# A change to a kernel

A Trainium2 kernel in Tile for eight cores. Each change is traced through the code before it is run; then its result is given, and at the end why.

## The inputs

From the reference program:

~~~python
kernel_name = 'mk_metaformer_d1_conv_nchw512_r4_e4b340'
~~~

The reference program's inputs, by name, type and shape, before any split over the cores:

~~~text
x: bfloat16 [16, 128, 32, 32]
L0_conv_Wq: bfloat16 [8, 128, 16]
L0_conv_Wk: bfloat16 [8, 128, 16]
L0_conv_Wv: bfloat16 [8, 128, 16]
L0_conv_Wproj: bfloat16 [128, 128]
L0_conv_bproj: bfloat16 [128]
L0_ffn_w_gating: bfloat16 [128, 16]
L0_ffn_w1: bfloat16 [16, 128, 512]
L0_ffn_w2: bfloat16 [16, 512, 128]
~~~

## The kernel

This version passes the check below. Lines that stand in the diff are not repeated here, as marked.

~~~python
import numpy as np
import concourse.bass as bass
from concourse import mybir
F32 = mybir.dt.float32
BF = mybir.dt.bfloat16
U32 = mybir.dt.uint32
ALU = mybir.AluOpType
ACTF = mybir.ActivationFunctionType
AX = mybir.AxisListType
def input_shard_spec():
    return {"x": (("core_a", "core_b", "hbm"), None, None, None)}
def _consts():
    import ml_dtypes
    k = np.arange(128)
    ident = np.eye(128)
    upper = (k[:, None] < k[None, :]).astype(np.float32)
    ones = np.ones((128, 128))
    sel = (k[:, None] == 32 * (k[None, :] // 32) + 16).astype(np.float32)
    iota = np.tile(np.arange(256)[None, :], (128, 1))
    cb = np.concatenate([ident, upper, ones, sel, iota], axis=1).astype(ml_dtypes.bfloat16)
    ebase = np.tile(256.0 * np.arange(16)[None, :], (128, 1))
    kb = (k % 32 == 16).astype(np.float32)[:, None]
    mhalf = np.full((128, 8), -0.5)
    cf = np.concatenate([ebase, kb, mhalf], axis=1).astype(np.float32)
    return cb, cf
def kernel(tc, ins, outs):
    nc = tc.nc
    out = outs[0]
    x = ins["x"]
    cbn, cfn = _consts()
    cb_d = nc.inline_tensor(cbn, name="cbn")
    cf_d = nc.inline_tensor(cfn, name="cfn")
    from contextlib import ExitStack
    with ExitStack() as es:
        cp = es.enter_context(tc.sbuf_pool(name="const", bufs=1))
        bp = es.enter_context(tc.sbuf_pool(name="batch", bufs=2))
        pp = es.enter_context(tc.sbuf_pool(name="pexp", bufs=6))
        wp = es.enter_context(tc.sbuf_pool(name="work", bufs=2))
# ... lines 39 to 45 stand in the diff
        wst = cp.tile([128, 3, 8, 16], BF, name="wst")
        wqk = cp.tile([128, 2, 8, 32], BF, name="wqk")
        wpr = cp.tile([128, 2, 128], BF, name="wpr")
        wgb = cp.tile([128, 16], BF, name="wgb")
# ... lines 50 to 56 stand in the diff
            nc.sync.dma_start(out=X[0][:, hh * 512:(hh + 1) * 512], in_=x[0].rearrange("c h w -> c (h w)")[:, hh * 512:(hh + 1) * 512])
        nc.scalar.dma_start(out=cb[:], in_=cb_d[:])
        for i, n in enumerate(("L0_conv_Wq", "L0_conv_Wk", "L0_conv_Wv")):
            (nc.scalar, nc.sync, nc.sync)[i].dma_start(out=wst[:, i], in_=ins[n].rearrange("h c d -> c h d"))
        nc.scalar.dma_start(out=cf[:], in_=cf_d[:])
        nc.sync.dma_start(out=X[1][:], in_=x[1].rearrange("c h w -> c (h w)"))
        nc.sync.dma_start(out=wgb[:], in_=ins["L0_ffn_w_gating"][:, :])
        for hg in range(2):
            for h in range(4):
                r = (hg * 4 + h) * 16
                nc.sync.dma_start(out=wpr[32 * h:32 * h + 16, hg, :], in_=ins["L0_conv_Wproj"][r:r + 16, :])
        nc.sync.dma_start(out=wpr[16:17, 0, :], in_=ins["L0_conv_bproj"][None, :])
        ident, upper, ones, sel, iota = (cb[:, 0:128], cb[:, 128:256], cb[:, 256:384], cb[:, 384:512], cb[:, 512:768])
        ebase, kb, mhalf = cf[:, 0:16], cf[:, 16:17], cf[:, 17:25]
        nc.gpsimd.tensor_copy(wqk[:, :, :, 0:16], wst[:, 0:2])
        nc.gpsimd.tensor_copy(wgf[:], wgb[:])
        nc.scalar.preload_act_table_set("natural_log_exp_and_others")
        def late_loads(after):
            for hh in range(2):
                d = nc.sync.dma_start(out=w1[:, hh * 8:hh * 8 + 8], in_=ins["L0_ffn_w1"][hh * 8:hh * 8 + 8].rearrange("e d h -> d e h"))
                tc.add_manual_dep(d.ins, after.ins.name, mybir.DependencyInfo(mybir.DependencyClass.Sync, mybir.DependencyReason.DATA), reason="late")
            for hh in range(2):
                d = nc.sync.dma_start(out=w2[:, hh * 8:hh * 8 + 8], in_=ins["L0_ffn_w2"][hh * 8:hh * 8 + 8].rearrange("e (p t) d -> p e t d", t=4))
                tc.add_manual_dep(d.ins, after.ins.name, mybir.DependencyInfo(mybir.DependencyClass.Sync, mybir.DependencyReason.DATA), reason="late")
        vaug = []
        for b in range(2):
            va = bp.tile([128, 8, 8, 32], BF, name="vaug")
            (nc.vector if b == 0 else nc.gpsimd).memset(va[:, :, :, 16:32], 1.0)
# ... lines 85 to 106 stand in the diff
                nc.scalar.activation(out=rs[:], in_=rs[:], func=ACTF.Exp, scale=-0.5)
            else:
# ... lines 109 to 161 stand in the diff
                x1c[b] = bp.tile([128, 1024], F32, name="x1c")
                tn[b] = bp.tile([128, 8, 128], BF, name="tn")
                lg[b] = bp.tile([128, 8, 16], F32, name="lg")
                mv2[b] = bp.tile([128, 8, 2], F32, name="mv2")
# ... lines 166 to 272 stand in the diff
                xi_d = xi_ds[b]
                scs = []
                for k in range(2):
# ... lines 276 to 297 stand in the diff
                        for i in range(2):
                            e = ep * 2 + i
                            v.tensor_scalar(out=C[:, j, i, :], in0=iota, scalar1=pc[:, j, e:e + 1], scalar2=gs[:, j, e:e + 1], op0=ALU.is_equal, op1=ALU.mult)
                    ps = mtile([128, 512], F32)
# ... lines 302 to 356 stand in the diff
        zbig = pp.tile([128, 16, 128], BF, name="zbig", bufs=1)
        nc.gpsimd.memset(zbig[:], 0.0)
        xi_ds, eo_ds = {}, {}
        for b in range(2):
            eo_ds[b] = dp.tile([4224, 128], BF, name="eo%d" % b)
            nc.sync.dma_start(out=eo_ds[b][4096:4224, :], in_=zbig[:, 0, :])
        xi_ds[0] = dp.tile([4096, 128], BF, name="xi0")
# ... lines 364 to 372 stand in the diff
        O = {}
        def emit_S(g):
            ps = psS.tile([128, 2, 512], F32, name="s")
            for i, (b, t, hg, s, h) in enumerate(groups[g]):
                nc.tensor.matmul(ps[:, i, :], lhsT=kT[b][32 * h:32 * h + 32, hg, s * 128:(s + 1) * 128], rhs=qT[b][32 * h:32 * h + 32, hg, t * 512:(t + 1) * 512], start=True, stop=True)
            n = len(groups[g])
            p = pp.tile([128, 2, 512], BF, name="P")
            a = nc.scalar.activation(out=p[:, 0:n, :], in_=ps[:, 0:n, :], func=ACTF.Exp)
            if g == 4:
                late_loads(a)
            P[g] = p
        def emit_AV(g):
            p = P.pop(g)
            for i, (b, t, hg, s, h) in enumerate(groups[g]):
                if s == 0 and h == 0:
                    O[b, t, hg] = psO.tile([128, 512], F32, name="o")
                o = O[b, t, hg]
                nc.tensor.matmul(o[32 * h:32 * h + 32, :], lhsT=vaug[b][:, s, hg * 4 + h, :], rhs=p[:, i, :], start=(s == 0), stop=(s == 7))
# ... lines 391 to 411 stand in the diff
            emit_S(0)
            emit_S(1)
            emit_S(2)
            for g in range(0, ng, 2):
                if g > 0:
                    emit_S(g + 2) if g + 2 < ng else None
                if g + 3 < ng:
                    emit_S(g + 3)
# ... lines 420 to 434 stand in the diff
~~~

## The check

Each version is built for the chip and then run in the instruction-level simulator with its race detector on. The run must end, and the outputs must be finite and agree with the reference within bounds. A version can fail by a data race, a semaphore race, a deadlock, NaN or inf, wrong values, a read of memory that it has not written, or a refusal by the build. The simulator fills memory that was never written with NaN and refuses most reads of bytes that still belong to an earlier tile. Tile gives a tile its slot at its first write; tiles of one tag take their slots in the order in which the code first writes them, while other ready work may be reordered; a deadlock over slots is found when the kernel is built. The race detector takes semaphore waits and drains, with what follows from them, as order. Queue order serves between TensorE's matmuls and transposes, except in the row-tile case below; on another engine it does not order a compute instruction's write after an earlier compute instruction's read, whatever the distance. It also counts as data races, when nothing orders them, two engines on one PSUM bank and 32-partition quadrant, reads included; two matmuls from different row tiles of one tiling mode into one bank and quadrant; and two Pool instructions in which different Q7 cores both read or both write the same 16 partitions, the cores being counted from each operand's start partition. A wait on an engine's compute instruction covers its earlier compute instructions. Most reads of SBUF or PSUM bytes last written under another tensor's name are refused, padding included.

## Change 1, to the kernel above

~~~diff
--- before.py
+++ after.py
@@ -39,7 +39,7 @@
         dp = es.enter_context(tc.tile_pool(name="dram", bufs=1, space=bass.MemoryType.DRAM))
         psS = es.enter_context(tc.psum_pool(name="psS", bufs=3))
         psO = es.enter_context(tc.psum_pool(name="psO", bufs=1))
-        psM = es.enter_context(tc.psum_pool(name="psM", bufs=1))
+        psM = es.enter_context(tc.psum_pool(name="psM", bufs=2))
         X = [bp.tile([128, 1024], BF, name="X") for _ in range(2)]
         cb = cp.tile([128, 768], BF, name="cb")
         cf = cp.tile([128, 25], F32, name="cf")
@@ -50,7 +50,7 @@
         w1 = cp.tile([128, 16, 512], BF, name="w1")
         w2 = cp.tile([128, 16, 4, 128], BF, name="w2")
         wgf = cp.tile([128, 16], F32, name="wgf")
-        wsum = cp.tile([128, 16], F32, name="wsum")
+        wgc = cp.tile([128, 16], F32, name="wgc")
         nc.gpsimd.memset(wqk[:], 0.0)
         nc.gpsimd.memset(wpr[:], 0.0)
         for hh in range(2):
@@ -85,22 +85,23 @@
             vaug.append(va)
         wide = [True]
         def mtile(shape, dt):
+            n = 1
+            for v in shape[1:]:
+                n *= v
             if wide[0]:
-                n = 1
-                for v in shape[1:]:
-                    n *= v
                 t = psS.tile([128, 2048 if dt == BF else 1024], dt, name="s")
-                ap = t[:, 0:n]
-                if len(shape) == 3:
-                    ap = ap.rearrange("p (a b) -> p a b", a=shape[1])
-                elif len(shape) == 4:
-                    ap = ap.rearrange("p (a b c) -> p a b c", a=shape[1], b=shape[2])
-                return ap
-            return psM.tile(shape, dt, name="m")[:]
+            else:
+                t = psM.tile([128, 512 if dt == BF else 256], dt, name="m")
+            ap = t[:, 0:n]
+            if len(shape) == 3:
+                ap = ap.rearrange("p (a b) -> p a b", a=shape[1])
+            elif len(shape) == 4:
+                ap = ap.rearrange("p (a b c) -> p a b c", a=shape[1], b=shape[2])
+            return ap
         qT, kT, XT = [None, None], [None, None], [None, None]
         def rstd_of(mv, n, eps, name, use_act):
             ve = wp.tile([128, n], F32, name=name + "v")
-            nc.vector.tensor_scalar(out=ve[:], in0=mv[:, :, 1], scalar1=eps, scalar2=None, op0=ALU.add)
+            nc.vector.tensor_scalar(out=ve[:], in0=mv, scalar1=eps, scalar2=None, op0=ALU.add)
             rs = wp.tile([128, n], F32, name=name + "r")
             if use_act:
                 nc.scalar.activation(out=rs[:], in_=ve[:], func=ACTF.Ln)
@@ -109,53 +110,65 @@
                 nc.gpsimd.tensor_tensor(out=rs[:], in0=ve[:], in1=mhalf[:, 0:n], op=ALU.pow)
             return rs
         def prologue(b):
-            tp = mtile([128, 1024], BF)
-            for j in range(8):
-                nc.tensor.transpose(tp[:, j * 128:(j + 1) * 128], X[b][:, j * 128:(j + 1) * 128], ident)
-                if j == 3:
-                    yield 1
             XT[b] = bp.tile([128, 8, 128], BF, name="XT")
-            nc.vector.tensor_copy(XT[b][:].rearrange("p j c -> p (j c)"), tp[:])
-            yield
+            qT[b] = bp.tile([128, 2, 1024], BF, name="qT")
+            kT[b] = bp.tile([128, 2, 1024], BF, name="kT")
+            w = wide[0]
+            nj = 8 if w else 4
+            for j0 in range(0, 8, nj):
+                tp = mtile([128, nj * 128], BF)
+                for j in range(nj):
+                    nc.tensor.transpose(tp[:, j * 128:(j + 1) * 128], X[b][:, (j0 + j) * 128:(j0 + j + 1) * 128], ident)
+                nc.vector.tensor_copy(XT[b][:, j0:j0 + nj].rearrange("p j c -> p (j c)"), tp)
+                yield 0.45, 0
             st = wp.tile([128, 8, 6], F32, name="st")
             mv = wp.tile([128, 8, 2], F32, name="mv")
             for j in range(8):
                 nc.vector.bn_stats(out=st[:, j, :], in_=XT[b][:, j, :])
                 nc.vector.bn_aggr(out=mv[:, j, :], in_=st[:, j, :])
-            rs = rstd_of(mv, 8, 1e-6, "p", b == 0)
+                yield 0.35, 0
+            rs = rstd_of(mv[:, :, 1], 8, 1e-6, "p", b == 0)
+            yield 0.1, 0 if w else 3
             xs = bp.tile([128, 8, 128], BF, name="xs")
             for j in range(8):
                 nc.vector.tensor_scalar(out=xs[:, j, :], in0=XT[b][:, j, :], scalar1=mv[:, j, 0:1], scalar2=rs[:, j:j + 1], op0=ALU.subtract, op1=ALU.mult)
+                yield 0.15, 2 if j == 7 else 0
             xsf = xs[:].rearrange("p j c -> p (j c)")
-            qT[b] = bp.tile([128, 2, 1024], BF, name="qT")
-            kT[b] = bp.tile([128, 2, 1024], BF, name="kT")
+            cw = 1024 if w else 256
             for hg in range(2):
                 for which in range(2):
-                    for c in range(2):
-                        ps = mtile([128, 512], F32)
-                        nc.tensor.matmul(ps[:], lhsT=wqk[:, which, hg * 4:hg * 4 + 4, :].rearrange("p h d -> p (h d)"), rhs=xsf[:, c * 512:(c + 1) * 512], start=True, stop=True)
+                    for c in range(0, 1024, cw):
+                        ps = mtile([128, cw], F32)
+                        for c2 in range(0, cw, 512):
+                            n = min(512, cw)
+                            nc.tensor.matmul(ps[:, c2:c2 + n], lhsT=wqk[:, which, hg * 4:hg * 4 + 4, :].rearrange("p h d -> p (h d)"), rhs=xsf[:, c + c2:c + c2 + n], start=True, stop=True)
                         if which == 0:
-                            nc.vector.tensor_scalar(out=qT[b][:, hg, c * 512:(c + 1) * 512], in0=ps[:], scalar1=0.25, scalar2=None, op0=ALU.mult)
+                            nc.vector.tensor_scalar(out=qT[b][:, hg, c:c + cw], in0=ps, scalar1=0.25, scalar2=None, op0=ALU.mult)
+                        elif w:
+                            nc.scalar.activation(out=kT[b][:, hg, c:c + cw], in_=ps, func=ACTF.Identity, bias=kb)
                         else:
-                            nc.vector.tensor_scalar(out=kT[b][:, hg, c * 512:(c + 1) * 512], in0=ps[:], scalar1=kb, scalar2=None, op0=ALU.add)
-                        yield
-            for jj in range(2):
-                ps = mtile([128, 4, 8, 16], F32)
-                for j in range(4):
-                    nc.tensor.matmul(ps[:, j].rearrange("p h d -> p (h d)"), lhsT=xs[:, jj * 4 + j, :], rhs=wst[:, 2].rearrange("p h d -> p (h d)"), start=True, stop=True)
-                nc.vector.tensor_copy(vaug[b][:, jj * 4:jj * 4 + 4, :, 0:16], ps[:])
-                yield
+                            nc.vector.tensor_scalar(out=kT[b][:, hg, c:c + cw], in0=ps, scalar1=kb, scalar2=None, op0=ALU.add)
+                        yield 0.4, 0
+            nv = 4 if w else 2
+            for jj in range(0, 8, nv):
+                ps = mtile([128, nv, 128], F32)
+                for j in range(nv):
+                    nc.tensor.matmul(ps[:, j], lhsT=xs[:, jj + j, :], rhs=wst[:, 2].rearrange("p h d -> p (h d)"), start=True, stop=True)
+                nc.vector.tensor_copy(vaug[b][:, jj:jj + nv, :, 0:16], ps.rearrange("p j (h d) -> p j h d", h=8))
+                yield 0.4, 0
         On = {}
         x1T, x1c, tn, lg, mv2, rs2 = {}, {}, {}, {}, {}, {}
         def norm_o(b, tcn, hg, osb):
-            den = mtile([128, 512], F32)
-            nc.tensor.matmul(den[:], lhsT=sel, rhs=osb[:], start=True, stop=True)
             o = wp.tile([128, 512], BF, name="On%d" % hg)
-            rc = wp.tile([128, 512], F32, name="rc")
-            nc.vector.reciprocal(rc[:], den[:])
-            nc.vector.tensor_tensor(out=o[:], in0=osb[:], in1=rc[:], op=ALU.mult)
             On[b, tcn, hg] = o
-            yield
+            cw = 512 if wide[0] else 256
+            for c in range(0, 512, cw):
+                den = mtile([128, cw], F32)
+                nc.tensor.matmul(den, lhsT=sel, rhs=osb[:, c:c + cw], start=True, stop=True)
+                rc = wp.tile([128, cw], F32, name="rc")
+                nc.vector.reciprocal(rc[:], den)
+                nc.vector.tensor_tensor(out=o[:, c:c + cw], in0=osb[:, c:c + cw], in1=rc[:], op=ALU.mult)
+                yield 0.65, 0 if c + cw < 512 else 2
         def post(b, tcn):
             if tcn == 0:
                 x1T[b] = bp.tile([128, 8, 128], F32, name="x1T")
@@ -166,107 +179,115 @@
                 rs2[b] = bp.tile([128, 8], F32, name="rs2")
             o = [On[b, tcn, 0], On[b, tcn, 1]]
             j0 = tcn * 4
-            pa = mtile([128, 512], F32)
-            for hg in range(2):
-                nc.tensor.matmul(pa[:], lhsT=wpr[:, hg, :], rhs=o[hg][:], start=(hg == 0), stop=(hg == 1))
-            nc.vector.tensor_tensor(out=x1T[b][:, j0:j0 + 4, :].rearrange("p j c -> p (j c)"), in0=pa[:], in1=XT[b][:, j0:j0 + 4, :].rearrange("p j c -> p (j c)"), op=ALU.add)
-            yield
-            pb = mtile([128, 4, 128], F32)
-            for j in range(4):
+            nj = 4 if wide[0] else 2
+            for ja in range(0, 4, nj):
+                pa = mtile([128, nj * 128], F32)
                 for hg in range(2):
-                    nc.tensor.matmul(pb[:, j, :], lhsT=o[hg][:, j * 128:(j + 1) * 128], rhs=wpr[:, hg, :], start=(hg == 0), stop=(hg == 1))
-                if j == 1:
-                    yield 1
-            nc.vector.tensor_tensor(out=x1c[b][:, tcn * 512:(tcn + 1) * 512], in0=pb[:].rearrange("p j c -> p (j c)"), in1=X[b][:, tcn * 512:(tcn + 1) * 512], op=ALU.add)
-            yield
+                    nc.tensor.matmul(pa, lhsT=wpr[:, hg, :], rhs=o[hg][:, ja * 128:(ja + nj) * 128], start=(hg == 0), stop=(hg == 1))
+                nc.vector.tensor_tensor(out=x1T[b][:, j0 + ja:j0 + ja + nj, :].rearrange("p j c -> p (j c)"), in0=pa, in1=XT[b][:, j0 + ja:j0 + ja + nj, :].rearrange("p j c -> p (j c)"), op=ALU.add)
+                yield 0.45, 0
+            for ja in range(0, 4, nj):
+                pb = mtile([128, nj, 128], F32)
+                for j in range(nj):
+                    for hg in range(2):
+                        nc.tensor.matmul(pb[:, j, :], lhsT=o[hg][:, (ja + j) * 128:(ja + j + 1) * 128], rhs=wpr[:, hg, :], start=(hg == 0), stop=(hg == 1))
+                nc.vector.tensor_tensor(out=x1c[b][:, (j0 + ja) * 128:(j0 + ja + nj) * 128], in0=pb.rearrange("p j c -> p (j c)"), in1=X[b][:, (j0 + ja) * 128:(j0 + ja + nj) * 128], op=ALU.add)
+                yield 0.45, 0
             st = wp.tile([128, 4, 6], F32, name="st2")
             for j in range(4):
                 nc.vector.bn_stats(out=st[:, j, :], in_=x1T[b][:, j0 + j, :])
                 nc.vector.bn_aggr(out=mv2[b][:, j0 + j, :], in_=st[:, j, :])
-            ve = wp.tile([128, 4], F32, name="ve2")
-            nc.vector.tensor_scalar(out=ve[:], in0=mv2[b][:, j0:j0 + 4, 1], scalar1=1e-5, scalar2=None, op0=ALU.add)
-            nc.gpsimd.tensor_tensor(out=rs2[b][:, j0:j0 + 4], in0=ve[:], in1=mhalf[:, 0:4], op=ALU.pow)
-            for j in range(j0, j0 + 4):
-                nc.vector.tensor_scalar(out=tn[b][:, j, :], in0=x1T[b][:, j, :], scalar1=mv2[b][:, j, 0:1], scalar2=rs2[b][:, j:j + 1], op0=ALU.subtract, op1=ALU.mult)
+                yield 0.35, 0
+            rs = rstd_of(mv2[b][:, j0:j0 + 4, 1], 4, 1e-5, "q", wide[0])
+            nc.gpsimd.tensor_copy(rs2[b][:, j0:j0 + 4], rs[:])
             pl = mtile([128, 4, 16], F32)
             for j in range(4):
-                if j == 2:
-                    yield 1
-                nc.tensor.matmul(pl[:, j, :], lhsT=x1c[b][:, (j0 + j) * 128:(j0 + j + 1) * 128], rhs=wgf[:], start=True, stop=True)
-            nc.vector.tensor_copy(lg[b][:, j0:j0 + 4, :], pl[:])
-            yield
+                nc.tensor.matmul(pl[:, j, :], lhsT=x1c[b][:, (j0 + j) * 128:(j0 + j + 1) * 128], rhs=wgc[:], start=True, stop=True)
+            nc.vector.tensor_copy(lg[b][:, j0:j0 + 4, :], pl)
+            yield 0.7, 1
+            for j in range(j0, j0 + 4):
+                nc.vector.tensor_scalar(out=tn[b][:, j, :], in0=x1T[b][:, j, :], scalar1=mv2[b][:, j, 0:1], scalar2=rs[:, j - j0:j - j0 + 1], op0=ALU.subtract, op1=ALU.mult)
+                yield 0.2, 0
         def bc(ap, shape):
-            return ap.unsqueeze(2).to_broadcast(shape)
+            return ap.unsqueeze(len(shape) - 1).to_broadcast(shape)
         def moe(b):
             S3 = [128, 8, 16]
+            S4 = [128, 8, 2, 16]
             v = nc.vector
-            mean = mv2[b][:, :, 0]
-            t0 = wp.tile(S3, F32, name="g0")
-            v.tensor_tensor(out=t0[:], in0=wsum[:].unsqueeze(1).to_broadcast(S3), in1=bc(mean, S3), op=ALU.mult)
-            l2 = wp.tile(S3, F32, name="g1")
-            v.tensor_tensor(out=l2[:], in0=lg[b][:], in1=t0[:], op=ALU.subtract)
+            l2 = lg[b]
             m1 = wp.tile([128, 8], F32, name="m1")
             v.tensor_reduce(out=m1[:], in_=l2[:], axis=AX.X, op=ALU.max)
             d = wp.tile(S3, F32, name="gd")
             v.tensor_tensor(out=d[:], in0=l2[:], in1=bc(m1[:], S3), op=ALU.subtract)
-            mk = wp.tile([128, 8, 2, 16], BF, name="mk")
+            mk = wp.tile(S4, BF, name="mk")
             v.tensor_scalar(out=mk[:, :, 0, :], in0=d[:], scalar1=0.0, scalar2=None, op0=ALU.is_ge)
+            yield 0.6, 0
             d2 = wp.tile(S3, F32, name="gd2")
             v.scalar_tensor_tensor(out=d2[:], in0=mk[:, :, 0, :], scalar=-1e30, in1=d[:], op0=ALU.mult, op1=ALU.add)
             m2 = wp.tile([128, 8], F32, name="m2")
             v.tensor_reduce(out=m2[:], in_=d2[:], axis=AX.X, op=ALU.max)
             v.tensor_tensor(out=mk[:, :, 1, :], in0=d2[:], in1=bc(m2[:], S3), op=ALU.is_ge)
+            yield 0.6, 0
             dr = wp.tile(S3, F32, name="gdr")
-            v.tensor_tensor(out=dr[:], in0=d[:], in1=bc(rs2[b][:], S3), op=ALU.mult)
+            nc.gpsimd.tensor_tensor(out=dr[:], in0=d[:], in1=bc(rs2[b][:], S3), op=ALU.mult)
+            m2r = wp.tile([128, 8], F32, name="m2r")
+            nc.gpsimd.tensor_tensor(out=m2r[:], in0=m2[:], in1=rs2[b][:], op=ALU.mult)
+            yield 0.1, 3
             ee = wp.tile(S3, F32, name="gee")
             nc.scalar.activation(out=ee[:], in_=dr[:], func=ACTF.Exp)
-            m2r = wp.tile([128, 8], F32, name="m2r")
-            v.tensor_tensor(out=m2r[:], in0=m2[:], in1=rs2[b][:], op=ALU.mult)
             e2 = wp.tile([128, 8], F32, name="e2")
             nc.scalar.activation(out=e2[:], in_=m2r[:], func=ACTF.Exp)
-            z = wp.tile([128, 8], F32, name="z")
-            v.tensor_reduce(out=z[:], in_=ee[:], axis=AX.X, op=ALU.add)
-            dn = wp.tile([128, 8], F32, name="dn")
-            v.scalar_tensor_tensor(out=dn[:], in0=z[:], scalar=1e-9, in1=e2[:], op0=ALU.mult, op1=ALU.add)
-            v.tensor_scalar(out=dn[:], in0=dn[:], scalar1=1.0, scalar2=None, op0=ALU.add)
-            gg = wp.tile([128, 2, 8], F32, name="gg")
-            v.reciprocal(gg[:, 0, :], dn[:])
-            v.tensor_tensor(out=gg[:, 1, :], in0=gg[:, 0, :], in1=e2[:], op=ALU.mult)
-            pos = mtile([128, 9, 32], F32)
+            pos = mtile([128, 8, 32], F32)
             v8 = mk[:].rearrange("p j k e -> p j (k e)")
             nc.tensor.matmul(pos[:, 0:8, :], lhsT=upper, rhs=v8, start=True, stop=False, skip_group_check=True)
             for j in range(7):
                 n = 7 - j
                 nc.tensor.matmul(pos[:, j + 1:8, :], lhsT=ones, rhs=v8[:, j, :].unsqueeze(1).to_broadcast([128, n, 32]), start=False, stop=(j == 6), skip_group_check=True)
+            pv = wp.tile(S4, F32, name="pv")
+            v.tensor_copy(pv[:].rearrange("p j k e -> p j (k e)"), pos)
+            yield 0.6, 0
+            pt = mtile([128, 16], F32)
             for j in range(8):
-                nc.tensor.matmul(pos[:, 8, :], lhsT=ones, rhs=v8[:, j, :], start=False, stop=(j == 7), skip_group_check=True)
-            pv = wp.tile([128, 9, 2, 16], F32, name="pv")
-            v.tensor_copy(pv[:].rearrange("p j k e -> p j (k e)"), pos[:])
+                nc.tensor.matmul(pt, lhsT=ones, rhs=mk[:, j, 0, :], start=(j == 0), stop=(j == 7))
             cnt = wp.tile([128, 16], F32, name="cnt")
-            v.tensor_scalar(out=cnt[:], in0=pv[:, 8, 0, :], scalar1=256.0, scalar2=None, op0=ALU.min)
-            v.tensor_tensor(out=pv[:, 0:8, 1, :], in0=pv[:, 0:8, 1, :], in1=cnt[:].unsqueeze(1).to_broadcast(S3), op=ALU.add)
-            pm = wp.tile([128, 2, 8, 16], F32, name="pm")
-            for k in range(2):
-                v.scalar_tensor_tensor(out=pm[:, k], in0=pv[:, 0:8, k, :], scalar=1.0, in1=mk[:, :, k, :], op0=ALU.add, op1=ALU.mult)
-            pc = wp.tile(S3, F32, name="pc")
-            v.tensor_tensor(out=pc[:], in0=pm[:, 0], in1=pm[:, 1], op=ALU.add)
-            v.tensor_scalar(out=pc[:], in0=pc[:], scalar1=-1.0, scalar2=None, op0=ALU.add)
-            gt = wp.tile([128, 2, 8, 16], F32, name="gt")
-            for k in range(2):
-                v.tensor_tensor(out=gt[:, k], in0=mk[:, :, k, :], in1=bc(gg[:, k, :], S3), op=ALU.mult)
-            gs = wp.tile(S3, F32, name="gs")
-            v.tensor_tensor(out=gs[:], in0=gt[:, 0], in1=gt[:, 1], op=ALU.add)
-            ixf = wp.tile([128, 2, 8], F32, name="ixf")
-            for k in range(2):
-                q = wp.tile(S3, F32, name="ixa")
-                v.tensor_scalar(out=q[:], in0=pv[:, 0:8, k, :], scalar1=255.5, scalar2=1e6, op0=ALU.is_ge, op1=ALU.mult)
-                v.tensor_tensor(out=q[:], in0=q[:], in1=pv[:, 0:8, k, :], op=ALU.add)
-                v.tensor_tensor(out=q[:], in0=q[:], in1=ebase.unsqueeze(1).to_broadcast(S3), op=ALU.add)
-                v.tensor_tensor(out=q[:], in0=q[:], in1=mk[:, :, k, :], op=ALU.mult)
-                v.tensor_reduce(out=ixf[:, k, :], in_=q[:], axis=AX.X, op=ALU.add)
-            ix = wp.tile([128, 2, 8], U32, name="ix")
+            v.tensor_scalar(out=cnt[:], in0=pt, scalar1=256.0, scalar2=None, op0=ALU.min)
+            yield 0.4, 0
+            v.tensor_tensor(out=pv[:, :, 1, :], in0=pv[:, :, 1, :], in1=cnt[:].unsqueeze(1).to_broadcast(S3), op=ALU.add)
+            z = wp.tile([128, 8], F32, name="z")
+            v.tensor_reduce(out=z[:], in_=ee[:], axis=AX.X, op=ALU.add)
+            dn = wp.tile([128, 8], F32, name="dn")
+            v.scalar_tensor_tensor(out=dn[:], in0=z[:], scalar=1e-9, in1=e2[:], op0=ALU.mult, op1=ALU.add)
+            yield 0.6, 0
+            v.tensor_scalar(out=dn[:], in0=dn[:], scalar1=1.0, scalar2=None, op0=ALU.add)
+            gg = wp.tile([128, 2, 8], F32, name="gg")
+            v.reciprocal(gg[:, 0, :], dn[:])
+            v.tensor_tensor(out=gg[:, 1, :], in0=gg[:, 0, :], in1=e2[:], op=ALU.mult)
+            yield 0.4, 0
+            if b == 1:
+                pm = wp.tile(S4, F32, name="pm")
+                v.scalar_tensor_tensor(out=pm[:], in0=pv[:], scalar=1.0, in1=mk[:], op0=ALU.add, op1=ALU.mult)
+                pc = wp.tile(S3, F32, name="pc")
+                v.tensor_tensor(out=pc[:], in0=pm[:, :, 0], in1=pm[:, :, 1], op=ALU.add)
+                v.tensor_scalar(out=pc[:], in0=pc[:], scalar1=-1.0, scalar2=None, op0=ALU.add)
+                gt = wp.tile([128, 2, 8, 16], F32, name="gt")
+                for k in range(2):
+                    v.tensor_tensor(out=gt[:, k], in0=mk[:, :, k, :], in1=bc(gg[:, k, :], S3), op=ALU.mult)
+                gs = wp.tile(S3, F32, name="gs")
+                v.tensor_tensor(out=gs[:], in0=gt[:, 0], in1=gt[:, 1], op=ALU.add)
+                yield 1, 0
+            g = nc.gpsimd
+            q = wp.tile(S4, F32, name="ixa")
+            g.tensor_scalar(out=q[:], in0=pv[:], scalar1=255.5, scalar2=1e6, op0=ALU.is_ge, op1=ALU.mult)
+            g.tensor_tensor(out=q[:], in0=q[:], in1=pv[:], op=ALU.add)
+            q2 = wp.tile(S4, F32, name="ixb")
+            g.tensor_tensor(out=q2[:], in0=q[:], in1=ebase.unsqueeze(1).to_broadcast([128, 16, 16]).rearrange("p (j k) e -> p j k e", k=2), op=ALU.add)
+            g.tensor_tensor(out=q2[:], in0=q2[:], in1=mk[:], op=ALU.mult)
+            yield 0.1, 3
+            ixf = wp.tile([128, 8, 2], F32, name="ixf")
+            v.tensor_reduce(out=ixf[:], in_=q2[:], axis=AX.X, op=ALU.add)
+            ix = wp.tile([128, 8, 2], U32, name="ix")
             v.tensor_scalar(out=ix[:], in0=ixf[:], scalar1=4096.0, scalar2=None, op0=ALU.min)
-            yield
+            yield 0.5, 0
             eo_d = eo_ds[b]
             xg = bp.tile([128, 16, 256], BF, name="xg")
             if b == 0:
@@ -276,22 +297,28 @@
                     for j in range(8):
                         tg = wp.tile([128, 128], BF, name="tg", bufs=4)
                         v.tensor_scalar(out=tg[:], in0=tn[b][:, j, :], scalar1=gg[:, k, j:j + 1], scalar2=None, op0=ALU.mult)
-                        d = nc.gpsimd.indirect_dma_start(out=xi_d[0:4096, :], out_offset=bass.IndirectOffsetOnAxis(ap=ix[:, k, j:j + 1], axis=0), in_=tg[:], in_offset=None, bounds_check=4095, oob_is_err=False)
+                        dd = nc.gpsimd.indirect_dma_start(out=xi_d[0:4096, :], out_offset=bass.IndirectOffsetOnAxis(ap=ix[:, j, k:k + 1], axis=0), in_=tg[:], in_offset=None, bounds_check=4095, oob_is_err=False)
                         for q in scs:
-                            tc.declare_no_dep(d.ins, q.ins, reason="scatters write distinct rows")
-                        scs.append(d)
-                    yield
+                            tc.declare_no_dep(dd.ins, q.ins, reason="scatters write distinct rows")
+                        scs.append(dd)
+                        yield 0.1, 1
+                yield 0, 3
+                xrs = []
+                for ep in range(8):
+                    xr = wp.tile([128, 2, 2, 128], BF, name="xr", bufs=8)
+                    dd = nc.sync.dma_start(out=xr[:].rearrange("p e s d -> p (e s) d"), in_=xi_d[ep * 512:(ep + 1) * 512, :].rearrange("(q p) d -> p q d", p=128))
+                    for q in scs:
+                        tc.add_manual_dep(dd.ins, q.ins.name, mybir.DependencyInfo(mybir.DependencyClass.Sync, mybir.DependencyReason.DATA), reason="scattered rows")
+                    xrs.append(xr)
+                yield 0, 5
             for ep in range(8):
                 if b == 0:
-                    xr = wp.tile([128, 2, 2, 128], BF, name="xr", bufs=3)
-                    d = nc.sync.dma_start(out=xr[:].rearrange("p e s d -> p (e s) d"), in_=xi_d[ep * 512:(ep + 1) * 512, :].rearrange("(q p) d -> p q d", p=128))
-                    for q in scs:
-                        tc.add_manual_dep(d.ins, q.ins.name, mybir.DependencyInfo(mybir.DependencyClass.Sync, mybir.DependencyReason.DATA), reason="scattered rows")
+                    xr = xrs[ep]
                     ps = mtile([128, 512], BF)
                     for q in range(4):
                         nc.tensor.transpose(ps[:, q * 128:(q + 1) * 128], xr[:, q // 2, q % 2, :], ident)
-                    v.tensor_copy(xg[:, 2 * ep:2 * ep + 2, :].rearrange("p i c -> p (i c)"), ps[:])
-                    yield
+                    v.tensor_copy(xg[:, 2 * ep:2 * ep + 2, :].rearrange("p i c -> p (i c)"), ps)
+                    yield 0.5, 0
                 else:
                     C = wp.tile([128, 8, 2, 256], BF, name="C", bufs=1)
                     for j in range(8):
@@ -302,55 +329,64 @@
                     for j in range(8):
                         nc.tensor.matmul(ps[:], lhsT=tn[b][:, j, :], rhs=C[:, j].rearrange("p i c -> p (i c)"), start=(j == 0), stop=(j == 7))
                     nc.scalar.activation(out=xg[:, 2 * ep:2 * ep + 2, :].rearrange("p i c -> p (i c)"), in_=ps[:], func=ACTF.Copy)
-                    yield
-            for ep in range(8):
-                hTs = []
-                for i in range(2):
-                    e = ep * 2 + i
-                    hT = wp.tile([128, 4, 256], BF, name="hT", bufs=4)
-                    hTs.append(hT)
-                    for hh in range(2):
-                        ph = mtile([128, 2, 256], F32)
-                        for q in range(2):
-                            h = hh * 2 + q
-                            nc.tensor.matmul(ph[:, q, :], lhsT=w1[:, e].rearrange("p (c t) -> p t c", t=4)[:, h, :], rhs=xg[:, e, :], start=True, stop=True)
-                        if b == 1 and hh == 0:
-                            nc.scalar.activation(out=hT[:, 2 * hh:2 * hh + 2, :], in_=ph[:], func=ACTF.Relu)
-                        else:
-                            v.tensor_scalar(out=hT[:, 2 * hh:2 * hh + 2, :], in0=ph[:], scalar1=0.0, scalar2=None, op0=ALU.max)
-                        yield
-                po = mtile([128, 4, 128], F32)
-                for i in range(2):
-                    e = ep * 2 + i
-                    for q in range(2):
-                        for h in range(4):
-                            nc.tensor.matmul(po[:, 2 * i + q, :], lhsT=hTs[i][:, h, q * 128:(q + 1) * 128], rhs=w2[:, e, h, :], start=(h == 0), stop=(h == 3))
-                        if i == 0 or q == 0:
-                            yield 1
-                eo = wp.tile([128, 4, 128], BF, name="eo")
-                v.tensor_copy(eo[:], po[:])
-                nc.sync.dma_start(out=eo_d[ep * 512:(ep + 1) * 512, :].rearrange("(q p) d -> p q d", p=128), in_=eo[:])
-                yield
+                    yield 1, 0
+            hTs = {}
+            def w1_part(e):
+                hT = wp.tile([128, 4, 256], BF, name="hT", bufs=4)
+                hTs[e] = hT
+                nh = 4 if wide[0] else 1
+                for h0 in range(0, 4, nh):
+                    ph = mtile([128, nh, 256], F32)
+                    for q in range(nh):
+                        nc.tensor.matmul(ph[:, q, :], lhsT=w1[:, e].rearrange("p (c t) -> p t c", t=4)[:, h0 + q, :], rhs=xg[:, e, :], start=True, stop=True)
+                    if wide[0] and e % 2:
+                        nc.scalar.activation(out=hT[:, h0:h0 + nh, :], in_=ph, func=ACTF.Relu)
+                    else:
+                        v.tensor_scalar(out=hT[:, h0:h0 + nh, :], in0=ph, scalar1=0.0, scalar2=None, op0=ALU.max)
+                    yield 0.4, 0
+            eos = {}
+            def w2_part(e):
+                hT = hTs.pop(e)
+                po = mtile([128, 2, 128], F32)
+                for q in range(2):
+                    for h in range(4):
+                        nc.tensor.matmul(po[:, q, :], lhsT=hT[:, h, q * 128:(q + 1) * 128], rhs=w2[:, e, h, :], start=(h == 0), stop=(h == 3))
+                if e % 2 == 0:
+                    eos[e // 2] = wp.tile([128, 4, 128], BF, name="eo")
+                eo = eos[e // 2]
+                v.tensor_copy(eo[:, 2 * (e % 2):2 * (e % 2) + 2, :], po)
+                if e % 2 == 1:
+                    ep = e // 2
+                    nc.sync.dma_start(out=eo_d[ep * 512:(ep + 1) * 512, :].rearrange("(q p) d -> p q d", p=128), in_=eo[:])
+                yield 0.8, 0
+            for e in range(17):
+                if e < 16:
+                    yield from w1_part(e)
+                if e > 0:
+                    yield from w2_part(e - 1)
+            yield 0, 2
             G = bp.tile([128, 8, 2, 128], BF, name="G")
             for j in range(8):
                 for k in range(2):
-                    nc.gpsimd.indirect_dma_start(out=G[:, j, k, :], out_offset=None, in_=eo_d[:], in_offset=bass.IndirectOffsetOnAxis(ap=ix[:, k, j:j + 1], axis=0))
-                yield
+                    nc.gpsimd.indirect_dma_start(out=G[:, j, k, :], out_offset=None, in_=eo_d[:], in_offset=bass.IndirectOffsetOnAxis(ap=ix[:, j, k:k + 1], axis=0))
+                yield 0, 2
+            yield 0, 4
             fin = bp.tile([128, 1024], BF, name="fin")
-            for c in range(2):
-                pf = mtile([128, 4, 128], F32)
-                for j in range(4):
+            nj = 4 if wide[0] else 2
+            for c in range(0, 8, nj):
+                pf = mtile([128, nj, 128], F32)
+                for j in range(nj):
                     for k in range(2):
-                        nc.tensor.matmul(pf[:, j, :], lhsT=G[:, c * 4 + j, k, :], rhs=ident, start=(k == 0), stop=(k == 1))
-                v.tensor_tensor(out=fin[:, c * 512:(c + 1) * 512], in0=pf[:].rearrange("p j c -> p (j c)"), in1=x1c[b][:, c * 512:(c + 1) * 512], op=ALU.add)
-                yield
+                        nc.tensor.matmul(pf[:, j, :], lhsT=G[:, c + j, k, :], rhs=ident, start=(k == 0), stop=(k == 1))
+                v.tensor_tensor(out=fin[:, c * 128:(c + nj) * 128], in0=pf.rearrange("p j c -> p (j c)"), in1=x1c[b][:, c * 128:(c + nj) * 128], op=ALU.add)
+                yield 0.5, 0
             every = cp.tile([128, 8, 1024], BF, name="every")
             with tc.collective(replica_groups=[list(range(8))], shared_outs=[every[:]], sems=1) as cc:
                 (recv,) = cc.sems
                 cc.remote_dma_broadcast_einops(every[:], fin[:], remote_sem=recv, repeat="R p f -> S p R f")
                 cc.wait_inc(recv, 16, acquire=[every[:]])
             nc.sync.dma_start(out=out.rearrange("(r b) c h w -> b c r (h w)", b=2)[b], in_=every[:])
-            yield
+            yield 0, 0
         for _ in prologue(0):
             pass
         ws = mtile([128, 16], F32)
@@ -364,9 +400,9 @@
         for q in range(2):
             nc.sync.dma_start(out=xi_ds[0][q * 2048:(q + 1) * 2048, :].rearrange("(q p) d -> p q d", p=128), in_=zbig[:])
         onesf = cp.tile([128, 128], F32, name="onesf")
-        nc.gpsimd.memset(onesf[:], 1.0)
-        nc.tensor.matmul(ws[:], lhsT=onesf[:], rhs=wgf[:], start=True, stop=True)
-        nc.vector.tensor_copy(wsum[:], ws[:])
+        nc.gpsimd.memset(onesf[:], 1.0 / 128)
+        nc.tensor.matmul(ws, lhsT=onesf[:], rhs=wgf[:], start=True, stop=True)
+        nc.vector.tensor_tensor(out=wgc[:], in0=wgf[:], in1=ws, op=ALU.subtract)
         blocks = [(b, t, hg, s, h) for b in range(2) for t in range(2) for hg in range(2) for s in range(8) for h in range(4)]
         groups = [blocks[i:i + 2] for i in range(0, len(blocks), 2)]
         P = {}
@@ -391,21 +427,34 @@
                 if s == 7 and h == 3:
                     osb = wp.tile([128, 512], BF, name="osb")
                     nc.vector.tensor_copy(osb[:], O.pop((b, t, hg))[:])
-                    front.append(norm_o(b, t, hg, osb))
+                    add(norm_o(b, t, hg, osb), True)
                     if hg == 1:
-                        front.append(post(b, t))
-        from collections import deque
-        front, back = deque(), deque()
-        back.append(prologue(1))
-        held = [None]
-        def step():
-            for dq in ((held[0],) if held[0] else (front, back)):
-                while dq:
-                    try:
-                        held[0] = dq if next(dq[0]) else None
-                        return
-                    except StopIteration:
-                        dq.popleft()
+                        add(post(b, t), True)
+        gens = []
+        now = [0]
+        debt = [0.0]
+        def add(gen, front_):
+            (gens.insert(nfront(), [gen, now[0] + 1, True]) if front_ else gens.append([gen, now[0], False]))
+        def nfront():
+            return sum(1 for q in gens if q[2])
+        def pump(budget):
+            now[0] += 1
+            debt[0] = max(debt[0] - budget, -budget)
+            while debt[0] < 0:
+                for q in list(gens):
+                    blocked = q[2] and any(r[2] for r in gens[:gens.index(q)])
+                    if q[1] <= now[0] and not blocked:
+                        try:
+                            c, dl = next(q[0])
+                        except StopIteration:
+                            gens.remove(q)
+                            break
+                        debt[0] += c
+                        q[1] = now[0] + dl
+                        break
+                else:
+                    return
+        add(prologue(1), False)
         ng = len(groups)
         wide[0] = False
         with tc.manual_schedule(engines={mybir.EngineType.PE}):
@@ -420,15 +469,13 @@
                 if g > 0:
                     emit_AV(g - 1)
                 emit_AV(g)
-                step()
-                step()
+                pump(0.8)
+                pump(0.8)
                 if g == 66:
-                    back.append(moe(0))
+                    add(moe(0), False)
             emit_AV(ng - 1)
         wide[0] = True
-        while front:
-            step()
+        while gens:
+            pump(5)
         for _ in moe(1):
             pass
-        while back:
-            step()
~~~

### Trace

1. Hunks in order.
 - `psM` goes from `bufs=1` to `bufs=2`.
 - `wsum` becomes `wgc`, same shape.
 - `mtile` always returns a slice: psS tag "s", or psM tag "m" at `512 if dt == BF else 256` columns.
 - `rstd_of` takes a slice. `prologue`, `norm_o` and `post` are cut into smaller pieces, and each yield gives a cost and a delay.
 - `moe` drops tags g0 and g1, widens "ixa", adds "ixb", reorders `ix`/`ixf` to [j, k], splits the count into `pt`, gives `xr` `bufs=8`, and splits the FFN into `w1_part`/`w2_part`.
 - `onesf` holds 1/128 and `wgc` is `wgf` minus `ws`.
 - `step` becomes `pump` over a list `gens`.

2. PSUM, counted in banks. A partition has 8 banks of 2048 bytes. `psS.tile([128, 2, 512], F32, name="s")` is 2*512*4 = 4096 bytes, so 2 banks; three slots take 6. In `mtile`, 1024 F32 or 2048 BF is also 4096. `psO` holds `[128, 512]` F32, 1 bank. Before, "m" took one bank, and 6 + 1 + 1 = 8: full. Now "m" is 256*4 = 1024 or 512*2 = 1024 bytes, two slots. Do two halves share the eighth bank? Tile pads a PSUM tile to one bank, and two live tiles never share a bank. Then psM needs 2 banks, and 6 + 1 + 2 = 9 > 8. The allocation does not fit.

3. Could half-bank slots be packed instead? Then slot 0 is read by `nc.vector.tensor_scalar(... in0=ps ...)` while TensorE fills slot 1 in the same bank and all four quadrants. The Trainium skill's PSUM page says that two engines on one bank and quadrant collide, even at disjoint columns. Tile's same-bank serialisation works within a tensor, and these would be two tensors. That reading would give a bank conflict rather than a pass, but step 2's padding rule speaks against it.

4. SBUF, since `xr` grows from 3 to 8 buffers. Per partition in bytes, small tiles rounded to 32.
 - Const: cb 1536, cf 128, wst 768, wqk 1024, wpr 512, wgb 32, w1 16384, w2 16384, wgf 64, wgc 64, every 16384, onesf 512. Sum 53792.
 - Batch: X 2048, vaug 4096, XT 2048, qT 4096, kT 4096, xs 2048, x1T 4096, x1c 4096, tn 2048, lg 512, mv2 64, rs2 32, xg 8192, G 4096, fin 2048. Sum 43616, twice is 87232.
 - pexp: P 6*2048 = 12288, zbig 4096. Sum 16384.
 - Work, two buffers: st 192, mv 64, pv 1024, pr 32, On0 and On1 2048, rc 2048 (the last `norm_o` starts with `wide[0]` true), osb 1024, st2 96, qv and qr 64, gd/gd2/gdr/gee 2048, mk 512, m1/m2/m2r/e2/z/dn 192, cnt 64, gg 64, pm 1024, pc 512, gt 1024, gs 512, ixa 1024, ixb 1024, ixf and ix 128, eo 1024. Sum 15744, twice is 31488.
 - Work, own counts: tg 1024, xr 8192, C 8192, hT 8192. Sum 25600.
 The total is 53792 + 87232 + 16384 + 31488 + 25600 = 214496.

5. Against the limit: the Trainium skill's SBUF page gives 224 KiB less 16 KiB of descriptor scratch, about 208 KiB = 212992. The sum is 1504 bytes over. The growth is xr +5120, ixa +1024, ixb +2048, g0/g1 -2048, pv -256, qv/qr against ve2 +64: +5952. The old total is then 208544, which fits. The limit is given as approximate, so this is a second, slightly weaker ground for the same refusal.

6. Gating mean: `onesf` of 1/128 makes `ws` the column mean of `wgf`, so x1c·(w - mean w) equals x·w - mean(x)·sum w. `wgc` is written before the main loop, and `post` reads it later. `ws` is the only PSUM input. The values agree.

7. Can `moe(0)` read `lg[0]` before `post(0, 1)` emits it? AV(63) is emitted at g = 64; call the pump count N.
 - Pump N+1 runs both halves of `norm_o`, whose delay ends at N+3.
 - Pump N+2 runs nothing.
 - Pump N+3 removes `norm_o` and runs the two `pa` pieces; N+4 runs the two `pb` pieces. `moe(0)` is then appended.
 - N+5 and N+6 run the four bn pieces, each with delay 0.
 `post` stays ahead in `gens`, and its first nonzero delay is `yield 0.7, 1`, after `nc.vector.tensor_copy(lg[b][:, j0:j0 + 4, :], pl)`. The write therefore precedes the read in program order, and Tile adds the wait.

8. Is `prologue(1)` finished before `emit_S(64)` at g = 62? Its cost is about 13, and 31 iterations give 49.6 of budget less about 9 of front work. It finishes in time.

9. Counting: `pos` now covers 8*32 = 256 columns, one start matmul over all of them. `pt` accumulates `mk[:, j, 0, :]` over j = 0..7, which matches the old column 8 for k = 0. The index tables use `ix[:, j, k:k + 1]` in both scatter and gather, matching `ixf` [j, k]. No disagreement remains.

10. FFN shapes: a narrow `ph` is [128, 1, 256] F32, 1024 bytes, within "m". Wide, it is [128, 4, 256], two banks, with each 256-column matmul inside one bank. A `w1_part` that straddles `wide[0] = True` keeps its smaller piece size and receives a larger tile, which is harmless. `hT` has four slots, with at most two experts live.

11. Pool work in `moe`: `q`, `q2`, `dr` and `m2r` are all SBUF over 128 partitions, each core on its own 16. `pv`, not `pos`, is what GpSimd reads, so no PSUM operand reaches it.

12. Weighing: step 2 is met at allocation, on every schedule, before any instruction could run: nine banks asked of eight. Step 4 independently puts SBUF about 1.5 KB past its budget. Only if slots smaller than a bank were packed would the bank conflict of step 3 come into play. The scheduling and arithmetic look sound. The forecast is that the build will refuse the kernel for lack of space.

Verdict before the run: the build refuses it (chance of passing: 7 in 100).

### Result

The version was refused by the build.

~~~text
ValueError: Not enough space for pool "work" with 55.75 kb per partition, max_allocated=0 in MemoryType.SB. There was 54.125 kb per partition left
Pool allocated at kernel.py:46
~~~

## Trying a fix

Steps 4 and 5 found this: "work" comes to 57088 bytes, the message's 55.75 kb, against 54.125 kb left: 1664 bytes too many. Single "ixa" and "ixb" buffers return 2048, each written once per `moe`. Step 2's ninth PSUM bank still stands behind it; `psM` at `bufs=1` supplies that.

~~~diff
--- before.py
+++ after.py
@@ -40,5 +40,5 @@
         psS = es.enter_context(tc.psum_pool(name="psS", bufs=3))
         psO = es.enter_context(tc.psum_pool(name="psO", bufs=1))
-        psM = es.enter_context(tc.psum_pool(name="psM", bufs=2))
+        psM = es.enter_context(tc.psum_pool(name="psM", bufs=1))
         X = [bp.tile([128, 1024], BF, name="X") for _ in range(2)]
         cb = cp.tile([128, 768], BF, name="cb")
@@ -277,8 +277,8 @@
                 yield 1, 0
             g = nc.gpsimd
-            q = wp.tile(S4, F32, name="ixa")
+            q = wp.tile(S4, F32, name="ixa", bufs=1)
             g.tensor_scalar(out=q[:], in0=pv[:], scalar1=255.5, scalar2=1e6, op0=ALU.is_ge, op1=ALU.mult)
             g.tensor_tensor(out=q[:], in0=q[:], in1=pv[:], op=ALU.add)
-            q2 = wp.tile(S4, F32, name="ixb")
+            q2 = wp.tile(S4, F32, name="ixb", bufs=1)
             g.tensor_tensor(out=q2[:], in0=q[:], in1=ebase.unsqueeze(1).to_broadcast([128, 16, 16]).rearrange("p (j k) e -> p j k e", k=2), op=ALU.add)
             g.tensor_tensor(out=q2[:], in0=q2[:], in1=mk[:], op=ALU.mult)
~~~

"work" falls to 55040 bytes, 384 under the room left, and PSUM returns to 6 + 1 + 1 banks. `moe(1)` asks for "ixa" and "ixb" only after `moe(0)` has been emitted in full. Each narrow PSUM piece is read before the next is written, so one "m" slot cannot deadlock. The main risk is a fault in the rewritten schedule or Pool operations that the refusal hid. Chance of passing: 77 in 100.

The patched version passed the check.

The run confirms that the patched version builds and passes in the simulator; it was not run on a chip. The patch cures the fault and keeps the eight `xr` buffers. It gives up the second "m" slot, and with it overlap between narrow pieces. The `psM` hunk was not tested alone, so the ninth bank is not proven as a second refusal. "each written once per `moe`" is false: each tile is allocated once per `moe` and written twice. Setting `bufs=1` on "pm" and "gt" would also have freed 2048 bytes.

## Why change 1 failed

The rule is that a pool's tags, each padded and multiplied by its own count, must fit in what the pools before it left; the build's message applies it to the pool "work". Before the change the pool took 5952 bytes less, 51136, which left 4288 to spare. PSUM is a separate matter that the message does not show: step 2's padding rule asks for a ninth bank.

On a chip. The build refuses this version, so no program exists and nothing reaches a chip.

The trace in hindsight. The leading cause was not the one reported. Step 12 rests the refusal on "nine banks asked of eight" and calls SBUF an independent second, yet the build stopped at SBUF. Steps 4 and 5 hold the reported cause, and their work total of 31488 + 25600 bytes matches the message exactly.

Step 5's "1504 bytes over" is right against its approximate limit but 160 bytes short of the real overrun. Those bytes lie outside "work", unexplained by printed lines. Step 5 left the limit approximate. The message settles that "work" does not fit, but it gives only the room left for that pool, so the 160 bytes may be a slightly lower limit.

Steps 2 and 3 remain untested. The nine-bank demand is likely a second refusal, but the patched version returns `psM` to one buffer in the same patch as the SBUF cure, so its pass does not separate the two. The sums of steps 7 and 8 recount correctly.

To carry over. When a change raises a tag's `bufs` or adds work tiles in a nearly full SBUF, add up every pool in bytes, tag by tag with padding and shared names. Treat a small overrun as a refusal in its own right, even where PSUM also looks full.
